# A change to a kernel

A Trainium2 kernel in raw Bass. Each change is traced through the code before it is run; then its result is given, and at the end why.

## The inputs

From the reference program:

~~~python
kernel_name = 'mk_conv_seq_d2_conv_nchw512_r4_c5bf84'
~~~

The reference program's inputs, by name, type and shape:

~~~text
x: float32 [8, 128, 32, 32]
L0_conv_ln1_g: float32 [128]
L0_conv_ln1_b: float32 [128]
L0_conv_in_w: float32 [384, 128]
L0_conv_in_b: float32 [384]
L0_conv_out_w: float32 [128, 128]
L0_conv_out_b: float32 [128]
L0_conv_ln2_g: float32 [128]
L0_conv_ln2_b: float32 [128]
L0_conv_fc1_w: float32 [256, 128]
L0_conv_fc1_b: float32 [256]
L0_conv_fc2_w: float32 [128, 256]
L0_conv_fc2_b: float32 [128]
L1_conv_wq: float32 [64, 128]
L1_conv_bq: float32 [64]
L1_conv_wk: float32 [64, 128]
L1_conv_bk: float32 [64]
L1_conv_wv: float32 [64, 128]
L1_conv_bv: float32 [64]
L1_conv_wo: float32 [128, 64]
L1_conv_bo: float32 [128]
~~~

## The kernel

This version passes the check below. Parts that the changes do not touch are left out, as marked.

~~~python
from contextlib import ExitStack
import concourse.bass as bass
from concourse import mybir
F32 = mybir.dt.float32
F32R = mybir.dt.float32r
BF16 = mybir.dt.bfloat16
ACT = mybir.ActivationFunctionType
ALU = mybir.AluOpType
AXIS_X = mybir.AxisListType.X
IMAGES, C, SIDE = 8, 128, 32
WIN = 8
KEYS = WIN * WIN
TOKENS = SIDE * SIDE
HALF = TOKENS // 2
WH = HALF // KEYS
# ... lines 16 to 19 left out
E = 64
# ... lines 21 to 23 left out
Q_, K_, O_, F1_, F2_ = 0, 1, 2, 3, 5
# ... lines 25 to 37 left out
    def follows(self, c):
        return not isinstance(self.i, int) or self.i + c >= 0
class Half:
    def __init__(self, loop, c):
        self.loop, self.c, self.par = loop, c, c % 2
    def n(self, back=0, times=1):
        return self.loop.number(2 * times, times * (self.c - back + 1))
    def of_parity(self, back=0, times=1):
        return self.loop.number(times, times * ((self.c - back) // 2 + 1))
    def follows(self, back):
        return not isinstance(self.loop.i, int) or 2 * self.loop.i + self.c - back >= 0
def build(nc, x, ln1_g, ln1_b, in_w, in_b, out_w, out_b, ln2_g, ln2_b, fc1_w, fc1_b, fc2_w, fc2_b,
          wq, bq, wk, bk, wv, bv, wo, bo, out):
    ctx = ExitStack()
    with ctx:
        def sb(name, shape, dt=F32):
            return ctx.enter_context(nc.sbuf_tensor(name, shape, dt))
        def sem(name):
            return ctx.enter_context(nc.semaphore(name))
        def sems(name, n):
            return [sem(f"{name}{k}") for k in range(n)]
# ... lines 59 to 66 left out
        G1, B1, G2, B2, INB, OUTB, FC1B, FC2B, BO, BQ = 0, 1, 2, 3, 4, 7, 8, 10, 11, 12
        kv_bias = sb("kv_bias", [128, 2 * E])
        wT = sb("wT", [128, 10, C])
# ... lines 70 to 76 left out
        head_a = sb("head_a", [128, 2])
        ident = sb("ident", [128, 128])
# ... lines 79 to 81 left out
        x_in = sb("x_in", [C, 2, HALF])
        x_res = sb("x_res", [C, 2, HALF])
# ... lines 84 to 87 left out
        xn = sb("xn", [C, HALF])
        xn_h = sb("xn_h", [C, HALF], F32R)
        xn_l = sb("xn_l", [C, HALF], F32R)
        q_h = sb("q_h", [C, HALF], F32R)
        q_l = sb("q_l", [C, HALF], F32R)
        k_h = sb("k_h", [C, HALF], F32R)
        k_l = sb("k_l", [C, HALF], F32R)
        v_tok = sb("v_tok", [128, PAIRS, C])
        qd_h = sb("qd_h", [C, 2, QUADS, HALF], F32R)
        qd_l = sb("qd_l", [C, 2, QUADS, HALF], F32R)
        kd_h = sb("kd_h", [C, 2, WH, 2, KEYS], F32R)
        kd_l = sb("kd_l", [C, 2, WH, 2, KEYS], F32R)
        vd = sb("vd", [128, 2, WH, 2, VB, QUADS])
        row_max = sb("row_max", [128, 2, HEADS])
        max_wide = sb("max_wide", [128, 2, HEADS, KEYS], BF16)
        probs = sb("probs", [128, 2, 2, QUADS, KEYS])
        inv_sum = sb("inv_sum", [128, HEADS])
        o_tok = sb("o_tok", [128, PAIRS, C])
        o_h = sb("o_h", [C, HALF], F32R)
        o_l = sb("o_l", [C, HALF], F32R)
        y1 = sb("y1", [C, HALF])
        stats2 = sb("stats2", [128, 4, 6])
        mv2 = sb("mv2", [128, 4, 2])
        rstd2 = sb("rstd2", [128, 4])
        yn_tok = sb("yn_tok", [128, 4, C])
        yn_h = sb("yn_h", [C, HALF], F32R)
        yn_l = sb("yn_l", [C, HALF], F32R)
        hid = sb("hid", [128, 2, HALF])
        hid_h = sb("hid_h", [128, 2, HALF], F32R)
        hid_l = sb("hid_l", [128, 2, HALF], F32R)
        y2 = sb("y2", [C, HALF])
        y2_h = sb("y2_h", [C, 2, HALF], F32R)
        y2_l = sb("y2_l", [C, 2, HALF], F32R)
        kv_tok = sb("kv_tok", [128, 2, 4, 2 * E])
        kvT = sb("kvT", [E, E])
        bT = sb("bT", [E, C])
        mT = sb("mT", [C, C])
        m_h = sb("m_h", [C, C], F32R)
        m_l = sb("m_l", [C, C], F32R)
        d_col = sb("d_col", [C, 1])
        out_sb = sb("out_sb", [C, 2, HALF])
# ... lines 129 to 133 left out
        p_a = [bank("p_a0"), bank("p_a1")]
        p_c = [bank("p_c0"), bank("p_c1")]
        p_d = bank("p_d")
        w_dma = sem("w_dma")
        const_set, ident_set, const_ready = sem("const_set"), sem("ident_set"), sem("const_ready")
        wT_ready, wT_kept, bias_ready, bias_kept = sem("wT_ready"), sem("wT_kept"), sem("bias_ready"), sem("bias_kept")
        ob_ready, ob_kept, w_scaled, w_high, w_ready = (
            sem("ob_ready"), sem("ob_kept"), sem("w_scaled"), sem("w_high"), sem("w_ready"))
        x_dma = sems("x_dma", 2)
        x_res_set = sem("x_res_set")
        xT_ready, ln1_stats, ln1_mv, ln1_var, ln1_rstd, xn_tok_set = (
            sem("xT_ready"), sem("ln1_stats"), sem("ln1_mv"), sem("ln1_var"), sem("ln1_rstd"), sem("xn_tok_set"))
        xnT_ready, xn_high, xn_low, xn_full = sem("xnT_ready"), sem("xn_high"), sem("xn_low"), sem("xn_full")
        q_ready, q_high, q_low, k_ready, k_high, k_low = (
# ... lines 148 to 154 stand in the diff
        oT_ready, o_high, o_low, proj_ready, y1_ready = (
            sem("oT_ready"), sem("o_high"), sem("o_low"), sem("proj_ready"), sem("y1_ready"))
        yT_ready, ln2_stats, ln2_mv, ln2_var, ln2_rstd, yn_tok_set = (
            sem("yT_ready"), sem("ln2_stats"), sem("ln2_mv"), sem("ln2_var"), sem("ln2_rstd"), sem("yn_tok_set"))
        ynT_ready, yn_high, yn_low = sem("ynT_ready"), sem("yn_high"), sem("yn_low")
        fc1_ready, hid_high, hid_full, hid_low = sems("fc1_ready", 2), sems("hid_high", 2), sems("hid_full", 2), sems("hid_low", 2)
        fc2_ready, y2_ready, y2_high, y2_low = sem("fc2_ready"), sem("y2_ready"), sem("y2_high"), sem("y2_low")
        kv_ready, kv_kept = sem("kv_ready"), sem("kv_kept")
        kvT_ready, kvT_kept, bT_ready, bT_kept = sem("kvT_ready"), sem("kvT_kept"), sem("bT_ready"), sem("bT_kept")
        mT_ready, mT_kept, m_high, m_low, d_kept = sem("mT_ready"), sem("mT_kept"), sem("m_high"), sem("m_low"), sem("d_kept")
        fin_ready, fin_kept = sems("fin_ready", 2), sems("fin_kept", 2)
        out_dma = sems("out_dma", 2)
        exp_table, silu_table = sem("exp_table"), sem("silu_table")
        pool_waits, pe_waits, dve_waits = sem("pool_waits"), sem("pe_waits"), sem("dve_waits")
        W_LOADS = 20
        def col(k, n=1, rows=128):
            return cols[0:rows, k:k + n]
        def in_windows(half, v):
            return half.rearrange("p (v win row c) -> p v win row c", v=2, win=4, row=WIN)[:, v]
        def in_rows(half, v):
            return half.rearrange("p (v row win c) -> p v win row c", v=2, row=WIN, win=4)[:, v]
# ... lines 176 to 189 left out
        def _(sp):
# ... lines 191 to 194 left out
            x_rows = x.rearrange("b c (h row) win -> b h c (row win)", h=2)
            def load_x(h):
                src = x_rows[h.loop.number(1, h.c // 2), h.par]
# ... lines 198 to 201 left out
                sp.dma_start(x_in[:, h.par, :], src).then_inc(x_dma[h.par], 16)
# ... lines 203 to 212 left out
            with nc.allow_non_contiguous_dma(reason="biases and gains, one element per partition"):
                load(col(INB, 3), column(in_b, 3))
                load(col(FC1B, 2), column(fc1_b, 2))
                for k, v in ((G1, ln1_g), (B1, ln1_b), (G2, ln2_g), (B2, ln2_b), (OUTB, out_b),
                             (FC2B, fc2_b), (BO, bo)):
                    load(col(k), column(v))
                load(col(BQ, rows=E), column(bq))
            load(kv_bias[:, 0:E], bass.AP(bk.tensor, 0, [[0, 128], [1, E]]))
            load(kv_bias[:, E:2 * E], bass.AP(bv.tensor, 0, [[0, 128], [1, E]]))
            def spread_q(h):
# ... lines 223 to 225 left out
                for j in range(QUADS):
                    head_pair = slice(32 * j, 32 * j + 32)
                    sp.dma_start(qd_h[head_pair, h.par, j, :].bitcast(F32), q_h[head_pair, :].bitcast(F32)).then_inc(q_high_dma, 16)
                sp.wait_ge(q_low, h.n())
                for j in range(QUADS):
                    head_pair = slice(32 * j, 32 * j + 32)
                    sp.dma_start(qd_l[head_pair, h.par, j, :].bitcast(F32), q_l[head_pair, :].bitcast(F32)).then_inc(q_low_dma, 16)
            def spread_v(h):
# ... lines 234 to 236 left out
                slot = vd[:, h.par].rearrange("row (p win) a d j -> row p win a (d j)", win=2)
                for a in range(2):
                    for win in range(2):
                        sp.dma_start(slot[64 * a:64 * a + 64, :, win, a, 0:KEYS],
                                     v_tok[64 * win:64 * win + 64, :, 64 * a:64 * a + 64]).then_inc(v_dma, 16)
            def store(loop, c):
                for half in range(2):
                    dst = out.rearrange("b c (h row) win -> b h c (row win)", h=2)[loop.number(1, c), half]
# ... lines 245 to 269 left out
        def _(pool):
            pool.memset(ident[:], 0.0).then_inc(ident_set, 1)
            pool.wait_ge(ident_set, 1)
            pool.affine_select(out=ident[:], in_=ident[:], compare_op=ALU.not_equal, fill=1.0, base=0,
                               pattern=[[-1, 128]], channel_multiplier=1).then_inc(ident_set, 1)
            pool.wait_ge(ident_set, 2)
            pool.tensor_scalar(neg_ident[:], ident[:], -1.0, None, ALU.mult).then_inc(const_ready, 1)
# ... lines 277 to 279 left out
            def residual(h):
                pool.wait_ge(x_dma[h.par], h.of_parity(times=16))
                if h.follows(2):
                    pool.wait_ge(y1_ready, h.n(2))
                waited()
                for v in range(2):
                    last = pool.tensor_scalar(in_windows(x_res[:, h.par, :], v), in_rows(x_in[:, h.par, :], v),
                                              out_b2[:, 0:1], None, ALU.add)
                last.then_inc(x_res_set, 1)
            def rstd(h, mv, mv_set, var_set, out_, out_set, read):
# ... lines 290 to 293 left out
                pool.tensor_scalar(out_[:], mv[:, :, 1], EPS, None, ALU.add).then_inc(var_set, 1)
                pool.wait_ge(var_set, h.n())
                pool.tensor_tensor(out_[:], out_[:], minus_half[:], ALU.pow).then_inc(out_set, 1)
            def hidden_low(h, t):
                pool.wait_ge(hid_high[t], h.n())
                pool.wait_ge(hid_full[t], h.n())
                if h.follows(1):
                    pool.wait_ge(fc2_ready, h.n(1))
                pool.tensor_tensor(hid_l[:, t], hid[:, t], hid_h[:, t].bitcast(F32), ALU.subtract).then_inc(hid_low[t], 1)
            def y2_low_part(h):
                pool.wait_ge(y2_high, h.n())
                pool.tensor_tensor(y2_l[:, h.par], y2[:], y2_h[:, h.par].bitcast(F32), ALU.subtract).then_inc(y2_low, 1)
# ... lines 306 to 314 left out
            def step(loop, b, with_a, with_next, with_c, with_tail):
# ... lines 316 to 318 left out
                if with_c:
                    rstd2_of(c)
                if with_a:
# ... lines 322 to 324 left out
                if with_c:
# ... lines 326 to 340 left out
        def _(pe):
            def three_passes(dst, blocks, moving):
                passes = [(weight, moving_part) for (b_h, b_l), (m_h, m_l) in zip(blocks, moving)
                          for weight, moving_part in ((b_h, m_h), (b_h, m_l), (b_l, m_h))]
                for k, (weight, moving_part) in enumerate(passes):
                    last = pe.matmul(dst, weight, moving_part, start=k == 0, stop=k == len(passes) - 1)
                return last
            def weights(b):
                return wh[:, b, :], wl[:, b, :]
            def load_weights():
# ... lines 351 to 355 left out
                for k, weight in enumerate(blocks):
                    pe.transpose(banks[k // 4][:, C * (k % 4):C * (k % 4) + C], weight, ident[:])
                pe.transpose(p_attn[0:E, C:2 * C], wo_rows[:], ident[:]).then_inc(wT_ready, 1)
                pe.wait_ge(wT_kept, 1)
                for k, (b, v) in enumerate(((0, B1), (1, B1), (2, B1), (4, B2), (5, B2))):
                    last = pe.matmul(p_d[:, k:k + 1], wT[:, b, :], col(v), start=True, stop=True)
                last.then_inc(bias_ready, 1)
                pe.wait_ge(bias_kept, 1)
                pe.matmul(p_d[:, 8:9], wT[:, 3, :], qkv_b[:, 2:3], start=True, stop=True).then_inc(ob_ready, 1)
            def a_transpose(h):
                pe.wait_ge(x_dma[h.par], h.of_parity(times=16))
                if h.follows(1):
                    pe.wait_ge(v_kept, h.n(1))
                for t in range(4):
                    last = pe.transpose(p_a[0][:, C * t:C * t + C], x_in[:, h.par, C * t:C * t + C], ident[:])
                last.then_inc(xT_ready, 1)
            def a_back(h):
                pe.wait_ge(xn_tok_set, h.n())
                if h.follows(1):
                    pe.wait_ge(k_high, h.n(1))
                if h.follows(1):
                    pe.wait_ge(k_low, h.n(1))
                for t in range(4):
                    last = pe.transpose(p_a[1][:, C * t:C * t + C], xn_tok[:, t, :], ident[:])
                last.then_inc(xnT_ready, 1)
            def a_q(h):
                pe.wait_ge(xn_high, h.n())
                pe.wait_ge(xn_low, h.n())
                three_passes(p_a[0][:], [weights(Q_)], [(xn_h[:], xn_l[:])]).then_inc(q_ready, 1)
            def a_k(h):
                pe.wait_ge(xn_full, h.n())
                three_passes(p_a[1][:], [weights(K_)], [(xn_h[:], xn_l[:])]).then_inc(k_ready, 1)
            def a_v(h):
                pe.wait_ge(q_high, h.n())
                pe.wait_ge(q_low, h.n())
                for p in range(PAIRS):
                    last = pe.matmul(p_a[0][:, C * p:C * p + C], xn[:, C * p:C * p + C], wv_cols[:],
                                     start=True, stop=True)
                last.then_inc(v_ready, 1)
# ... lines 395 to 401 stand in the diff
                    pe.wait_ge(max_ready[p - 1], h.n())
                for j in range(QUADS):
                    for win, rows in ((1, 2 * KEYS), (0, KEYS)):
                        last = pe.matmul(p_score[0:rows, 2 * KEYS * j:2 * KEYS * (j + 1)],
                                         qd_h[:, h.par, j, 2 * KEYS * p:2 * KEYS * p + rows],
                                         kd_h[:, h.par, 2 * p + win], start=True, stop=True)
                last.then_inc(score_ready[p], 1)
            def b_scoreT(h, p):
                pe.wait_ge(max_wide_ready[p], h.n())
                if p == 0:
                    pe.wait_ge(q_low_dma, h.n(times=16 * QUADS))
                    pe.wait_ge(kd_ready, h.n())
                    if h.follows(1):
                        pe.wait_ge(probs_ready[PAIRS - 1], h.n(1))
                else:
                    pe.wait_ge(probs_ready[p - 1], h.n())
                dst = p_scoreT[:].rearrange("row (win j q) -> row win j q", win=2, j=QUADS)
# ... lines 419 to 421 left out
                for win in range(2):
                    window = 2 * p + win
                    for k, (kd, qd) in enumerate(((kd_h, qd_h), (kd_h, qd_l), (kd_l, qd_h))):
                        last = pe.matmul(dst[:, win], kd[:, h.par, window], qd[:, h.par, :, KEYS * window:KEYS * (window + 1)],
                                         start=False, stop=win == 1 and k == 2, skip_group_check=True)
                last.then_inc(scoreT_ready[p], 1)
            def b_attn(h, p):
                pe.wait_ge(probs_ready[p], h.n())
                if p == 0:
                    pe.wait_ge(v_dma, h.n(times=16 * 4))
                    if h.follows(1):
                        pe.wait_ge(o_tok_ready[PAIRS - 1], h.n(1))
                else:
                    pe.wait_ge(o_tok_ready[p - 1], h.n())
                for win in range(2):
                    for j in range(QUADS):
                        last = pe.matmul(p_attn[64 * win:64 * win + 64, 2 * VB * j:2 * VB * (j + 1)],
                                         probs[:, p % 2, win, j, :],
                                         vd[:, h.par, 2 * p + win, :, :, j].rearrange("row a d -> row (a d)"),
                                         start=True, stop=True)
                last.then_inc(attn_ready[p], 1)
# ... lines 443 to 485 stand in the diff
                pe.wait_ge(kv_kept, loop.number(2, 2 * c + 2))
                if loop.follows(c - 1):
                    pe.wait_ge(fin_kept[1], loop.image(c - 1))
                for n in range(8):
                    tile = kv_tok[:, n // 4, n % 4]
                    last = pe.matmul(p_d[0:E, 0:E], tile[:, E:2 * E], tile[:, 0:E], start=n == 0, stop=n == 7)
                last.then_inc(kvT_ready, 1)
            def d_bT(loop, c):
                pe.wait_ge(kvT_kept, loop.image(c))
                pe.sem_inc(pe_waits, 1)
                pe.matmul(p_d[0:E, 0:C], kvT[:], wT[0:E, 9, :], start=True, stop=True).then_inc(bT_ready, 1)
            def d_mT(loop, c):
                pe.wait_ge(bT_kept, loop.image(c))
                pe.matmul(p_d[:, 0:C], wq_rows[:], bT[:], start=True, stop=True)
                pe.matmul(p_d[:, C:C + 1], bT[:], col(BQ, rows=E), start=True, stop=True).then_inc(mT_ready, 1)
            def d_final(loop, c, half):
# ... lines 502 to 508 left out
                three_passes(p_d[:], [(m_h[:], m_l[:])], [(y2_h[:, half], y2_l[:, half])]).then_inc(fin_ready[half], 1)
            def prologue(loop):
                a = loop.half(0)
                pe.wait_ge(ident_set, 2)
                a_transpose(a)
                load_weights()
                a_back(a)
                pe.wait_ge(w_ready, 1)
                a_q(a)
                a_k(a)
                a_v(a)
                a_transpose(loop.half(1))
            def step(loop, b, with_a, with_next, with_c, with_tail, with_d):
                a, next_a, c, tail = loop.half(b.c + 1), loop.half(b.c + 2), loop.half(b.c - 1), loop.half(b.c - 2)
# ... lines 523 to 544 stand in the diff
                    d_kvT(loop, -1)
                if with_a:
                    a_k(a)
                b_attn(b, 1)
                if with_a:
                    a_v(a)
                if with_d:
                    d_bT(loop, -1)
                b_scoreT(b, 2)
                if with_d:
                    d_mT(loop, -1)
                if with_next:
# ... lines 557 to 565 stand in the diff
                    c_fc1(c, 1)
                if with_d:
                    d_final(loop, -1, 1)
                b_attn(b, 3)
            def step_even(loop, more, c):
                step(loop, loop.half(0), True, more, c, c, False)
            def step_odd(loop, more, d):
                step(loop, loop.half(1), more, more, True, d, d)
            def epilogue(loop):
                c = loop.half(1)
                c_fc2(loop.half(0))
                c_transpose(c)
                c_kv(loop.half(0))
                c_project(c)
                c_yT(c)
# ... lines 581 to 592 left out
        def _(act):
            def load_exp_table(h):
                if h.follows(1):
                    act.wait_ge(exp_table, h.n(1))
                act.activation(table_sink[:, 0:1], ident[:, 0:1], ACT.Exp).then_inc(exp_table, 1)
            def load_silu_table(h):
                if h.follows(1):
                    act.wait_ge(silu_table, h.n(1))
                act.activation(table_sink[:, 1:2], ident[:, 0:1], ACT.Silu).then_inc(silu_table, 1)
            def a_xn(h):
                act.wait_ge(xnT_ready, h.n())
                if h.follows(1):
                    act.wait_ge(q_ready, h.n(1))
                if h.follows(1):
                    act.wait_ge(v_ready, h.n(1))
                for dst, done in ((xn_h, xn_high), (xn, xn_full)):
                    for v in range(2):
                        last = act.activation(in_windows(dst[:], v), in_rows(p_a[1][:], v), ACT.Copy)
                    last.then_inc(done, 1)
            def a_q(h):
                act.wait_ge(q_ready, h.n())
                if h.follows(1):
                    act.wait_ge(q_high_dma, h.n(1, times=16 * QUADS))
                act.activation(q_h[:], p_a[0][:], ACT.Identity, bias=qkv_b[:, 0:1]).then_inc(q_high, 1)
# ... lines 617 to 633 stand in the diff
                    act.wait_ge(v_dma, h.n(1, times=16 * 4))
                act.activation(v_tok[:], p_a[0][:], ACT.Copy).then_inc(v_kept, 1)
            def b_exp(h, p):
                act.wait_ge(scoreT_ready[p], h.n())
                if p < 2:
                    if h.follows(1):
                        act.wait_ge(attn_ready[p + 2], h.n(1))
                else:
                    act.wait_ge(attn_ready[p - 2], h.n())
                act.activation(probs[:, p % 2], p_scoreT[:].rearrange("row (win j q) -> row win j q", win=2, j=QUADS),
                               ACT.Exp, scale=SCORE_SCALE).then_inc(probs_ready[p], 1)
            def b_widen(h, p):
                act.wait_ge(max_ready[p], h.n())
                act.wait_ge(scoreT_ready[p - 2], h.n())
                act.activation(max_wide[:, p % 2], row_max[:, p % 2].unsqueeze(2).to_broadcast([128, HEADS, KEYS]),
                               ACT.Copy).then_inc(max_wide_ready[p], 1)
            def c_y2(h):
                act.wait_ge(y2_ready, h.n())
                if h.follows(2):
                    act.wait_ge(fin_ready[h.par], h.of_parity(2))
                act.activation(y2_h[:, h.par], y2[:], ACT.Copy).then_inc(y2_high, 1)
            def c_o(h):
# ... lines 656 to 667 stand in the diff
                    act.wait_ge(fc2_ready, h.n(1))
                if h.follows(1):
                    act.wait_ge(hid_low[t], h.n(1))
                act.activation(hid_h[:, t], p_c[t][:], ACT.Silu, bias=fc1_b2[:, t:t + 1]).then_inc(hid_high[t], 1)
                act.activation(hid[:, t], p_c[t][:], ACT.Silu, bias=fc1_b2[:, t:t + 1]).then_inc(hid_full[t], 1)
            def d_out(loop, c, half):
                act.wait_ge(fin_ready[half], loop.image(c))
                if loop.follows(c - 1):
                    act.wait_ge(out_dma[half], loop.image(c - 1, times=16))
                for v in range(2):
                    last = act.activation(in_rows(out_sb[:, half, :], v), in_windows(p_d[:], v), ACT.Identity,
                                          bias=d_col[:, 0:1])
                last.then_inc(fin_kept[half], 1)
            def prologue(loop):
                a = loop.half(0)
                act.wait_ge(ident_set, 2)
                act.wait_ge(const_ready, 4)
                act.wait_ge(bias_kept, 1)
# ... lines 686 to 692 stand in the diff
                if with_c:
                    c_o(c)
                load_exp_table(b)
                if with_a:
                    a_xn(a)
                b_exp(b, 0)
                b_widen(b, 2)
                if with_tail:
                    c_y2(tail)
                if with_a:
                    a_q(a)
# ... lines 704 to 719 stand in the diff
                    c_silu(c, 0)
                    c_silu(c, 1)
                if with_d:
                    d_out(loop, -1, 1)
            def step_even(loop, more, c):
                step(loop, loop.half(0), True, more, c, c, False)
            def step_odd(loop, more, d):
                step(loop, loop.half(1), more, more, True, d, d)
            def epilogue(loop):
                c = loop.half(1)
                c_y2(loop.half(0))
                c_o(c)
                c_yn(c)
                c_silu(c, 0)
# ... lines 734 to 739 left out
        def _(dve):
# ... lines 741 to 748 left out
            heads = ident[:].rearrange("p (j a d) -> p a j d", j=QUADS, a=2)
            for a in range(2):
                dve.tensor_reduce(head_a[:, a:a + 1], heads[:, a], mybir.AxisListType.XY, ALU.add).then_inc(const_ready, 1)
            def load_weights():
                dve.wait_ge(wT_ready, 1)
                dve.tensor_copy(wT[:, 0:4, :], p_score[:])
                dve.tensor_copy(wT[:, 4:8, :], p_scoreT[:])
                dve.tensor_copy(wT[0:E, 9, :], p_attn[0:E, C:2 * C])
                dve.tensor_copy(wT[:, 8, :], p_attn[:, 0:C]).then_inc(wT_kept, 1)
                dve.wait_ge(bias_ready, 1)
                dve.tensor_tensor(fc1_b2[:], p_d[:, 3:5], col(FC1B, 2), ALU.add)
                dve.tensor_tensor(qkv_b[:], p_d[:, 0:3], col(INB, 3), ALU.add).then_inc(bias_kept, 1)
                dve.wait_ge(wT_kept, 1)
                dve.tensor_scalar(w_full[:, Q_:K_ + 1, :], wT[:, 0:2, :], col(G1), None, ALU.mult)
                dve.tensor_copy(w_full[:, O_, :], wT[:, 3, :])
                dve.tensor_scalar(w_full[:, F1_:F1_ + 2, :], wT[:, 4:6, :], col(G2), None, ALU.mult)
                dve.tensor_scalar(wv_cols[:].rearrange("p (a d j) -> p a d j", a=2, d=DH),
                                  wT[:, 2, :].rearrange("p (j a d) -> p a d j", j=QUADS, a=2), col(G1), None, ALU.mult)
                dve.tensor_copy(w_full[:, F2_:F2_ + 2, :], wT[:, 6:8, :]).then_inc(w_scaled, 1)
# ... lines 768 to 770 left out
                dve.tensor_tensor(wl[:], w_full[:], wh[:].bitcast(F32), ALU.subtract).then_inc(w_ready, 1)
                dve.wait_ge(ob_ready, 1)
                dve.tensor_tensor(out_b2[:], p_d[:, 8:9], col(OUTB), ALU.add).then_inc(ob_kept, 1)
# ... lines 774 to 785 left out
            def normalise(h, dst, src, mv, rstd, rstd_set, done, read):
# ... lines 787 to 789 left out
                for t in range(4):
                    last = dve.tensor_scalar(dst[:, t, :], src[:, C * t:C * t + C], mv[:, t, 0:1], rstd[:, t:t + 1],
                                             ALU.subtract, ALU.mult)
# ... lines 793 to 797 left out
            def a_xn(h):
# ... lines 799 to 801 left out
                for v in range(2):
                    last = dve.tensor_tensor(in_windows(xn_l[:], v), in_rows(p_a[1][:], v),
                                             in_windows(xn_h[:].bitcast(F32), v), ALU.subtract)
                last.then_inc(xn_low, 1)
            def a_q(h):
                dve.wait_ge(q_high, h.n())
                if h.follows(1):
                    dve.wait_ge(q_low_dma, h.n(1, times=16 * QUADS))
                dve.scalar_tensor_tensor(q_l[:], p_a[0][:], qkv_b[:, 0:1], q_h[:].bitcast(F32),
                                         ALU.add, ALU.subtract).then_inc(q_low, 1)
            def a_k(h):
                dve.wait_ge(k_high, h.n())
                if h.follows(1):
                    dve.wait_ge(kd_ready, h.n(1))
                dve.scalar_tensor_tensor(k_l[:], p_a[1][:], qkv_b[:, 1:2], k_h[:].bitcast(F32),
                                         ALU.add, ALU.subtract).then_inc(k_low, 1)
            def a_k_low_blocks(h):
# ... lines 819 to 821 left out
                for a in range(2):
                    last = dve.tensor_scalar(kd_l[:, h.par, :, a, :],
                                             k_l[:].bitcast(F32).rearrange("p (win k) -> p win k", k=KEYS),
                                             head_a[:, a:a + 1], None, ALU.mult)
                last.then_inc(kd_ready, 1)
            def b_max(h, p):
                dve.wait_ge(score_ready[p], h.n())
                if p < 2:
                    if h.follows(1):
                        dve.wait_ge(max_wide_ready[p + 2], h.n(1))
                else:
                    dve.wait_ge(max_wide_ready[p - 2], h.n())
                dve.tensor_reduce(row_max[:, p % 2], p_score[:].rearrange("row (h k) -> row h k", h=HEADS), AXIS_X, ALU.max
                                  ).then_inc(max_ready[p], 1)
            def b_widen_first(h, p):
# ... lines 837 to 839 left out
                dve.tensor_copy(max_wide[:, p], row_max[:, p].unsqueeze(2).to_broadcast([128, HEADS, KEYS])
                                ).then_inc(max_wide_ready[p], 1)
            def b_norm(h, p):
                dve.wait_ge(attn_ready[p], h.n())
                if p == 0:
                    if h.follows(1):
                        dve.wait_ge(oT_ready, h.n(1))
                heads = p_attn[:, 0:HEADS * VB].rearrange("row (h d) -> row h d", h=HEADS)
                dve.reciprocal(inv_sum[:], heads[:, :, DH]).then_inc(inv_ready[p], 1)
                dve.wait_ge(inv_ready[p], h.n())
                dve.tensor_tensor(o_tok[:, p, :].rearrange("row (h d) -> row h d", h=HEADS), heads[:, :, 0:DH],
                                  inv_sum[:].unsqueeze(2).to_broadcast([128, HEADS, DH]), ALU.mult
                                  ).then_inc(o_tok_ready[p], 1)
            def c_o(h):
# ... lines 854 to 884 stand in the diff
                dve.tensor_scalar(kvT[:], p_d[0:E, 0:E], 1.0 / TOKENS, None, ALU.mult).then_inc(kvT_kept, 1)
            def d_bT(loop, c):
                dve.wait_ge(bT_ready, loop.image(c))
                dve.tensor_copy(bT[:], p_d[0:E, 0:C]).then_inc(bT_kept, 1)
            def d_mT(loop, c):
                dve.wait_ge(mT_ready, loop.image(c))
                if loop.follows(c - 1):
                    dve.wait_ge(fin_ready[1], loop.image(c - 1))
                if loop.follows(c - 1):
                    dve.wait_ge(fin_kept[1], loop.image(c - 1))
                dve.tensor_tensor(mT[:], p_d[:, 0:C], ident[:], ALU.add).then_inc(mT_kept, 1)
                dve.tensor_tensor(d_col[:], p_d[:, C:C + 1], col(BO), ALU.add).then_inc(d_kept, 1)
                dve.wait_ge(mT_kept, loop.image(c))
                dve.tensor_copy(m_h[:], mT[:]).then_inc(m_high, 1)
                dve.wait_ge(m_high, loop.image(c))
                dve.tensor_tensor(m_l[:], mT[:], m_h[:].bitcast(F32), ALU.subtract).then_inc(m_low, 1)
            def prologue(loop):
                a = loop.half(0)
                a_stats(a)
                load_weights()
                a_norm(a)
                a_xn(a)
                a_q(a)
                a_k(a)
                a_k_low_blocks(a)
                a_stats(loop.half(1))
                a_norm(loop.half(1))
            def step(loop, b, with_a, with_next, with_c, with_tail, with_d):
                a, next_a, c, tail = loop.half(b.c + 1), loop.half(b.c + 2), loop.half(b.c - 1), loop.half(b.c - 2)
                b_max(b, 0)
                b_widen_first(b, 0)
                if with_c:
# ... lines 917 to 945 stand in the diff
                if with_next:
                    a_stats(next_a)
                if with_c:
                    c_yn(c)
                b_norm(b, 2)
                if with_a:
                    a_k_low_blocks(a)
                if with_next:
                    a_norm(next_a)
                b_norm(b, 3)
            def step_even(loop, more, c):
                step(loop, loop.half(0), True, more, c, c, False)
            def step_odd(loop, more, d):
                step(loop, loop.half(1), more, more, True, d, d)
            def epilogue(loop):
# ... lines 961 to 964 left out
                c_y1(c)
                c_stats(c)
                c_norm(c)
# ... lines 968 to 991 left out
~~~

## The check

Each version is built for the chip and then run in the instruction-level simulator with its race detector on. The run must end, and the outputs must be finite and agree with the reference within bounds. A version can fail by a data race, a semaphore race, a deadlock, NaN or inf, wrong values, a read of memory that it has not written, or a refusal by the build. The simulator fills memory that was never written with NaN and refuses most reads of bytes that still belong to an earlier tile.

## Change 1, to the kernel above

~~~diff
--- before.py
+++ after.py
@@ -148,7 +148,7 @@
             sem("q_ready"), sem("q_high"), sem("q_low"), sem("k_ready"), sem("k_high"), sem("k_low"))
         v_ready, v_kept = sem("v_ready"), sem("v_kept")
         q_high_dma, q_low_dma, v_dma = sem("q_high_dma"), sem("q_low_dma"), sem("v_dma")
-        kd_high, kd_ready = sem("kd_high"), sem("kd_ready")
+        kd_high, kd_ready = sems("kd_high", 2), sem("kd_ready")
         score_ready, max_ready, max_wide_ready = sems("score_ready", 4), sems("max_ready", 4), sems("max_wide_ready", 4)
         scoreT_ready, probs_ready = sems("scoreT_ready", 4), sems("probs_ready", 4)
         attn_ready, inv_ready, o_tok_ready = sems("attn_ready", 4), sems("inv_ready", 4), sems("o_tok_ready", 4)
@@ -395,7 +395,8 @@
             def b_score(h, p):
                 if p == 0:
                     pe.wait_ge(q_high_dma, h.n(times=16 * QUADS))
-                    pe.wait_ge(kd_high, h.n())
+                    pe.wait_ge(kd_high[0], h.n())
+                    pe.wait_ge(kd_high[1], h.n())
                     if h.follows(1):
                         pe.wait_ge(max_ready[PAIRS - 1], h.n(1))
                 else:
@@ -443,43 +444,44 @@
             def c_transpose(h):
                 pe.wait_ge(o_tok_ready[PAIRS - 1], h.n())
                 if h.follows(1):
-                    pe.wait_ge(hid_high[1], h.n(1))
-                if h.follows(1):
-                    pe.wait_ge(hid_full[1], h.n(1))
+                    pe.wait_ge(hid_high[0], h.n(1))
+                if h.follows(1):
+                    pe.wait_ge(hid_full[0], h.n(1))
                 for p in range(PAIRS):
-                    last = pe.transpose(p_c[1][:, C * p:C * p + C], o_tok[:, p, :], ident[:])
+                    last = pe.transpose(p_c[0][:, C * p:C * p + C], o_tok[:, p, :], ident[:])
                 last.then_inc(oT_ready, 1)
             def c_project(h):
                 pe.wait_ge(o_high, h.n())
                 pe.wait_ge(o_low, h.n())
-                three_passes(p_c[1][:], [weights(O_)], [(o_h[:], o_l[:])]).then_inc(proj_ready, 1)
+                three_passes(p_c[0][:], [weights(O_)], [(o_h[:], o_l[:])]).then_inc(proj_ready, 1)
             def c_yT(h):
                 pe.wait_ge(y1_ready, h.n())
-                if h.follows(1):
-                    pe.wait_ge(kv_kept, h.n(1))
                 for t in range(4):
                     last = pe.transpose(p_c[0][:, C * t:C * t + C], y1[:, C * t:C * t + C], ident[:])
                 last.then_inc(yT_ready, 1)
             def c_back(h):
                 pe.wait_ge(yn_tok_set, h.n())
                 for t in range(4):
-                    last = pe.transpose(p_c[1][:, C * t:C * t + C], yn_tok[:, t, :], ident[:])
+                    last = pe.transpose(p_c[0][:, C * t:C * t + C], yn_tok[:, t, :], ident[:])
                 last.then_inc(ynT_ready, 1)
             def c_fc1(h, t):
                 pe.wait_ge(yn_high, h.n())
                 pe.wait_ge(yn_low, h.n())
+                if t == 1:
+                    if h.follows(1):
+                        pe.wait_ge(kv_kept, h.n(1))
                 three_passes(p_c[t][:], [weights(F1_ + t)], [(yn_h[:], yn_l[:])]).then_inc(fc1_ready[t], 1)
             def c_fc2(h):
                 pe.wait_ge(hid_high[0], h.n())
                 pe.wait_ge(hid_low[0], h.n())
                 pe.wait_ge(hid_high[1], h.n())
                 pe.wait_ge(hid_low[1], h.n())
-                three_passes(p_c[0][:], [weights(F2_), weights(F2_ + 1)],
+                three_passes(p_c[1][:], [weights(F2_), weights(F2_ + 1)],
                              [(hid_h[:, t], hid_l[:, t]) for t in range(2)]).then_inc(fc2_ready, 1)
             def c_kv(h):
                 pe.wait_ge(y2_ready, h.n())
                 for t in range(4):
-                    last = pe.matmul(p_c[0][:, C * t:C * t + C], y2[:, C * t:C * t + C], wT[:, 8, :],
+                    last = pe.matmul(p_c[1][:, C * t:C * t + C], y2[:, C * t:C * t + C], wT[:, 8, :],
                                      start=True, stop=True)
                 last.then_inc(kv_ready, 1)
             def d_kvT(loop, c):
@@ -523,22 +525,22 @@
                 b_score(b, 0)
                 if with_c:
                     c_transpose(c)
+                if with_a:
+                    a_back(a)
                 b_score(b, 1)
-                if with_a:
-                    a_back(a)
                 b_scoreT(b, 0)
+                if with_c:
+                    c_project(c)
+                b_score(b, 2)
                 if with_tail:
                     c_fc2(tail)
-                b_score(b, 2)
-                if with_c:
-                    c_project(c)
+                b_attn(b, 0)
+                if with_c:
+                    c_yT(c)
+                if with_a:
+                    a_q(a)
                 if with_tail:
                     c_kv(tail)
-                b_attn(b, 0)
-                if with_a:
-                    a_q(a)
-                if with_c:
-                    c_yT(c)
                 b_scoreT(b, 1)
                 b_score(b, 3)
                 if with_d:
@@ -557,9 +559,9 @@
                     a_transpose(next_a)
                 if with_c:
                     c_back(c)
+                b_attn(b, 2)
                 if with_d:
                     d_final(loop, -1, 0)
-                b_attn(b, 2)
                 b_scoreT(b, 3)
                 if with_c:
                     c_fc1(c, 0)
@@ -617,17 +619,16 @@
             def a_k(h):
                 act.wait_ge(k_ready, h.n())
                 if h.follows(1):
-                    act.wait_ge(kd_high, h.n(1))
+                    act.wait_ge(kd_high[0], h.n(1))
+                if h.follows(1):
+                    act.wait_ge(kd_high[1], h.n(1))
                 act.activation(k_h[:], p_a[1][:], ACT.Identity, bias=qkv_b[:, 1:2]).then_inc(k_high, 1)
-            def a_k_blocks(h):
+            def a_k_block(h, a):
                 if h.follows(2):
                     act.wait_ge(scoreT_ready[PAIRS - 1], h.n(2))
                 act.wait_ge(k_high, h.n())
-                for a in range(2):
-                    last = act.activation(kd_h[:, h.par, :, a, :],
-                                          k_h[:].bitcast(F32).rearrange("p (win k) -> p win k", k=KEYS),
-                                          ACT.Copy, scale=head_a[:, a:a + 1])
-                last.then_inc(kd_high, 1)
+                act.activation(kd_h[:, h.par, :, a, :], k_h[:].bitcast(F32).rearrange("p (win k) -> p win k", k=KEYS),
+                               ACT.Copy, scale=head_a[:, a:a + 1]).then_inc(kd_high[a], 1)
             def a_v(h):
                 act.wait_ge(v_ready, h.n())
                 if h.follows(1):
@@ -656,12 +657,12 @@
                 act.wait_ge(oT_ready, h.n())
                 if h.follows(1):
                     act.wait_ge(proj_ready, h.n(1))
-                act.activation(o_h[:], p_c[1][:], ACT.Copy).then_inc(o_high, 1)
+                act.activation(o_h[:], p_c[0][:], ACT.Copy).then_inc(o_high, 1)
             def c_yn(h):
                 act.wait_ge(ynT_ready, h.n())
                 if h.follows(1):
                     act.wait_ge(fc1_ready[1], h.n(1))
-                act.activation(yn_h[:], p_c[1][:], ACT.Copy).then_inc(yn_high, 1)
+                act.activation(yn_h[:], p_c[0][:], ACT.Copy).then_inc(yn_high, 1)
             def c_silu(h, t):
                 act.wait_ge(fc1_ready[t], h.n())
                 if h.follows(1):
@@ -686,7 +687,8 @@
                 a_xn(a)
                 a_q(a)
                 a_k(a)
-                a_k_blocks(a)
+                a_k_block(a, 0)
+                a_k_block(a, 1)
                 a_v(a)
             def step(loop, b, with_a, with_next, with_c, with_tail, with_d):
                 a, next_a, c, tail = loop.half(b.c + 1), loop.half(b.c + 2), loop.half(b.c - 1), loop.half(b.c - 2)
@@ -704,16 +706,15 @@
                 b_exp(b, 1)
                 if with_a:
                     a_k(a)
+                    a_k_block(a, 0)
+                    a_v(a)
+                    a_k_block(a, 1)
+                b_exp(b, 2)
                 b_widen(b, 3)
-                if with_a:
-                    a_v(a)
-                b_exp(b, 2)
                 if with_c:
                     c_yn(c)
                 if with_d:
                     d_out(loop, -1, 0)
-                if with_a:
-                    a_k_blocks(a)
                 b_exp(b, 3)
                 load_silu_table(b)
                 if with_c:
@@ -854,31 +855,31 @@
                 dve.wait_ge(o_high, h.n())
                 if h.follows(1):
                     dve.wait_ge(proj_ready, h.n(1))
-                dve.tensor_tensor(o_l[:], p_c[1][:], o_h[:].bitcast(F32), ALU.subtract).then_inc(o_low, 1)
+                dve.tensor_tensor(o_l[:], p_c[0][:], o_h[:].bitcast(F32), ALU.subtract).then_inc(o_low, 1)
             def c_y1(h):
                 dve.wait_ge(proj_ready, h.n())
                 dve.wait_ge(x_res_set, h.n())
                 if h.follows(1):
                     dve.wait_ge(y2_ready, h.n(1))
-                dve.tensor_tensor(y1[:], p_c[1][:], x_res[:, h.par, :], ALU.add).then_inc(y1_ready, 1)
+                dve.tensor_tensor(y1[:], p_c[0][:], x_res[:, h.par, :], ALU.add).then_inc(y1_ready, 1)
             def c_stats(h):
                 statistics(h, p_c[0], yT_ready, stats2, ln2_stats, mv2, ln2_mv, yn_tok_set)
             def c_norm(h):
                 normalise(h, yn_tok, p_c[0], mv2, rstd2, ln2_rstd, yn_tok_set, ynT_ready)
             def c_yn(h):
                 dve.wait_ge(yn_high, h.n())
-                dve.tensor_tensor(yn_l[:], p_c[1][:], yn_h[:].bitcast(F32), ALU.subtract).then_inc(yn_low, 1)
+                dve.tensor_tensor(yn_l[:], p_c[0][:], yn_h[:].bitcast(F32), ALU.subtract).then_inc(yn_low, 1)
             def c_y2(h):
                 dve.wait_ge(fc2_ready, h.n())
                 if h.follows(1):
                     dve.wait_ge(y2_low, h.n(1))
                 dve.wait_ge(y1_ready, h.n())
-                dve.scalar_tensor_tensor(y2[:], p_c[0][:], col(FC2B), y1[:], ALU.add, ALU.add).then_inc(y2_ready, 1)
+                dve.scalar_tensor_tensor(y2[:], p_c[1][:], col(FC2B), y1[:], ALU.add, ALU.add).then_inc(y2_ready, 1)
             def c_kv(h):
                 dve.wait_ge(kv_ready, h.n())
                 if h.follows(2):
                     dve.wait_ge(kvT_ready, h.of_parity(2))
-                dve.tensor_tensor(kv_tok[:, h.par], p_c[0][:].rearrange("row (t e) -> row t e", t=4),
+                dve.tensor_tensor(kv_tok[:, h.par], p_c[1][:].rearrange("row (t e) -> row t e", t=4),
                                   kv_bias[:].unsqueeze(1).to_broadcast([128, 4, 2 * E]), ALU.add).then_inc(kv_kept, 1)
             def d_kvT(loop, c):
                 dve.wait_ge(kvT_ready, loop.image(c))
@@ -917,29 +918,29 @@
                     c_o(c)
                 b_max(b, 1)
                 b_widen_first(b, 1)
+                if with_c:
+                    c_y1(c)
+                b_max(b, 2)
                 if with_a:
                     a_xn(a)
                 if with_tail:
                     c_y2(tail)
-                b_max(b, 2)
-                if with_c:
-                    c_y1(c)
+                b_norm(b, 0)
+                if with_c:
+                    c_stats(c)
+                if with_a:
+                    a_q(a)
                 if with_tail:
                     c_kv(tail)
-                b_norm(b, 0)
-                if with_c:
-                    c_stats(c)
-                if with_a:
-                    a_q(a)
                 b_max(b, 3)
                 if with_d:
                     d_kvT(loop, -1)
                 if with_a:
                     a_k(a)
+                if with_c:
+                    c_norm(c)
                 if with_d:
                     d_bT(loop, -1)
-                if with_c:
-                    c_norm(c)
                 b_norm(b, 1)
                 if with_d:
                     d_mT(loop, -1)
~~~

### Trace

1. Hunks in the diff's order.
- Semaphores: `kd_high` becomes two, `sems("kd_high", 2)`.
- PE `b_score`: for p == 0 it waits on both `kd_high[0]` and `kd_high[1]`.
- PE `c_transpose`, `c_project`, `c_back`: bank `p_c[1]` becomes `p_c[0]`. The transpose's waits move from `hid_high[1]`/`hid_full[1]` to index 0.
- PE `c_yT`: loses its `kv_kept` wait. `c_fc1` gains it for t == 1.
- PE `c_fc2`, `c_kv`: `p_c[0]` becomes `p_c[1]`.
- PE step order: `a_back` moves before `b_score(b, 1)`. `c_project` precedes `b_score(b, 2)` and `c_fc2(tail)` follows it. Then come `b_attn(b, 0)`, `c_yT`, `a_q`, `c_kv(tail)`. Later `b_attn(b, 2)` moves before `d_final`.
- ACT: `a_k` waits on both `kd_high`. `a_k_blocks` is split into `a_k_block(h, a)`. `c_o`, `c_yn` read `p_c[0]`. In the prologue and step the blocks move up next to `a_k` and `a_v`, and `b_widen(b, 3)` follows `b_exp(b, 2)`.
- DVE: `c_o`, `c_y1`, `c_yn` read `p_c[0]`; `c_y2`, `c_kv` read `p_c[1]`.
- DVE step order: `c_y1(c)`, `b_max(b, 2)`, `a_xn(a)`, `c_y2(tail)`, `b_norm(b, 0)`, `c_stats(c)`, `a_q(a)`, `c_kv(tail)`, `b_max(b, 3)`. `c_norm` moves before `d_bT`.

2. `kd_high`. Each semaphore receives one increment per half from `.then_inc(kd_high[a], 1)`, and the waits use `h.n()` or `h.n(1)`, which also count halves. For half 0 of image 0, `h.n()` is number(2, 1) = 1, met by the prologue's two blocks. `b_score` needs both, so both a-slices of `kd_h` have landed before it reads. Overwriting the parity slot waits for `scoreT_ready[PAIRS - 1]` of h-2, the last PE reader of that slot. The lines 819 to 821 are left out, so their waits cannot be read. One more semaphore gives about 120 in the printed declarations, under the 256 on the core, of which some are reserved.

3. Bank `p_c[0]`. Does each write follow the last reader?
- `c_transpose(h)` overwrites fc1 tile 0 of h-1, read by both Silu activations; `hid_high[0]` and `hid_full[0]` at `h.n(1)` cover them.
- `c_project` waits on `o_high` and `o_low`, the two readers of the transpose.
- `c_yT` waits on `y1_ready`, the reader of the projection.
- `c_back` waits on `yn_tok_set`, raised by the normalisation.
- `c_fc1(h, 0)` waits on `yn_high` and `yn_low`.

Every printed reader is covered.

4. Bank `p_c[1]`. `c_fc2` follows two Silu reads of fc1 tile 1. It waits `hid_high[1]` and `hid_low[1]`, and the pool raises `hid_low[1]` only after `pool.wait_ge(hid_full[t], h.n())`, so the second read is covered through the pool. `c_kv` waits on `y2_ready`, the reader of fc2. `c_fc1(h, 1)` waits on `kv_kept` at `h.n(1)`, the reader of kv. The wait removed from `c_yT` guarded a bank that kv no longer uses.

5. ACT order. `b_exp(b, 2)` waits on `scoreT_ready[2]` and `attn_ready[0]`. PE's `b_scoreT(b, 2)` needs `max_wide_ready[2]` and `probs_ready[1]`, both raised earlier on ACT. Only `b_scoreT(b, 3)` needs `max_wide_ready[3]`, and on PE it comes after `b_attn(b, 2)`, which needs `probs_ready[2]`. ACT's `a_v` waits for PE's `a_v`, which precedes `b_scoreT(b, 2)`. The ACT moves create no cycle among these.

6. DVE order. Can `c_y1(c)` run before `c_y2(tail)`? Its lines are:
`dve.wait_ge(proj_ready, h.n())`, `dve.wait_ge(x_res_set, h.n())`, `if h.follows(1): dve.wait_ge(y2_ready, h.n(1))`.
The only printed increment of `y2_ready` is in DVE `c_y2`, `...y1[:], ALU.add, ALU.add).then_inc(y2_ready, 1)`. The step sets `c = loop.half(b.c - 1)` and `tail = loop.half(b.c - 2)`, so the half one before c is exactly tail.

7. The first trips by number.
- Image 0, even step (b = 0): c would be half -1, which does not exist at the start.
- Image 0, odd step (b = 1): c is half 0 and `follows(1)` evaluates 2·0 + 0 - 1 = -1, false. No wait is issued, and the first tail does not exist yet. `c_y1` runs and `y1_ready` becomes 1; `y2_ready` is 0.
- Image 1, even step: b.c = 0, c has c = -1 (global half 1), tail has c = -2 (global half 0). `follows(1)` gives 2·1 - 1 - 1 = 0, true. `c.n(1)` is number(2, -1 - 1 + 1) = 2·1 - 1 = 1, so the wait is `y2_ready >= 1`. No `c_y2` has run, so the value is 0.

8. Is anything else able to supply that increment? `c_y2(tail)` for global half 0 stands later in the same DVE stream, after `c_y1(c)`, `b_max(b, 2)` and `a_xn(a)`. The DVE sequencer cannot pass its own wait; the Trainium skill describes the VectorE queue as strict FIFO. In the old order `c_y2(tail)` came before `c_y1(c)`, so the same wait closed at once. The wait itself is real: `c_y1` overwrites the single `y1` buffer that `c_y2(tail)` still reads, and the diff keeps the wait.

9. A middle trip has the same shape: image i, even step, needs 2i - 1 while only 2i - 2 have been counted. The last trip is never reached. The hang spreads: without DVE, `y1_ready` and `max_ready[2]` stop, so PE stops at `c_yT` or `b_score(b, 3)`.

10. Remaining places. PE's `c_yT(c)` before `c_kv(tail)` is possible only once `y1_ready` arrives, which this hang prevents. `c_norm` before `d_bT` on DVE does not hold back PE's `d_kvT`, which precedes both. The new `a_k_block` operands keep the engine, shape and dtype of the old activation, so no build rule is newly touched.

11. Weighing: the bank swap and `kd_high` split are covered by the printed waits. The DVE reorder puts a wait for `y2_ready` ahead of its only producer on the same engine, certain on every schedule from the second image onward. No earlier race was found in image 0's steps. The forecast is a deadlock.

Verdict before the run: it deadlocks (chance of passing: 2 in 100).

### Result

The version deadlocked.

~~~text
DeadlockException: Deadlock detected!
simulate(): machine quiescent with 15 timeline(s) still parked — deadlock:
  Core 0: DVE waits for an instruction of its own.
  The program has branches, so an instruction said to be still to come may never run.
  Core 0: DVE is stuck at I-2466 (TensorTensor, kernel.py:864): y2_ready (Sem195) is 0 and must be >= 1. DVE I-2481 (TensorScalarPtr, kernel.py:877) would add 1, but comes 9 instructions after this wait, on the same engine; 5 more instructions would add to it.
  Core 0: ACT is stuck at I-1930 (EventSemaphore, just before kernel.py:649): max_ready2 (Sem146) is 2 and must be >= 3. DVE I-2469 (TensorReduce, kernel.py:835) would add 1, but comes 2 instructions after I-2466, where DVE is stuck; 3 more instructions would add to it.
  Core 0: SP is stuck at I-149 (EventSemaphore, just before ker
~~~

## Trying a fix

Steps 6 to 8 found this fault. The message's DVE I-2466 is `c_y1(c)` waiting for `y2_ready` >= 1 at 0; I-2481, 9 instructions later, is `c_y2(tail)`. The repair here puts that producer first and keeps the guard on `y1`. The message is cut in SP's line.

~~~diff
--- before.py
+++ after.py
@@ -919,4 +919,6 @@
                 b_max(b, 1)
                 b_widen_first(b, 1)
+                if with_tail:
+                    c_y2(tail)
                 if with_c:
                     c_y1(c)
@@ -924,6 +926,4 @@
                 if with_a:
                     a_xn(a)
-                if with_tail:
-                    c_y2(tail)
                 b_norm(b, 0)
                 if with_c:
~~~

`c_y2(tail)` needs `fc2_ready`. PE reaches `c_fc2(tail)` after `b_score(b, 2)`, which needs only `max_ready[1]`, and after `c_project(c)`, whose `o_high` and `o_low` come earlier. Neither needs `c_y1(c)` or `b_max(b, 2)`, so no new cycle shows. ACT's `b_widen(b, 2)` then gets `max_ready[2]`. The remaining risk is a fault hidden by the hang, in the left-out Pool or epilogue lines. Chance of passing: 88 in 100.

The patched version passed the check.

The run confirms that with `c_y2(tail)` ahead of `c_y1(c)` the check passes; the patched version was not run on a chip. The patch cures the fault and keeps the wait that guards `y1`. It still runs `c_y1(c)` ahead of `b_max(b, 2)` and `a_xn(a)`, as the change does; its place ahead of `c_y2(tail)` is given up, which the wait never allowed. The pair could also stand after `b_max(b, 2)`, untested. The try named the left-out Pool and epilogue lines only as a risk.

## Why change 1 failed

An engine cannot pass its own wait, so an increment that stands later in the same stream can never close it. The rule comes from the code and from the deadlock message. Before the change the DVE step ran `c_y2(tail)` ahead of `c_y1(c)`, and that order alone protected these lines.

A chip would hang too (not run); the Trainium skill's page on debugging hangs lists unsatisfiable semaphore waits as a cause.

The trace in hindsight. Steps 6 to 8 decided it, and they hold.

Step 1, "In the prologue and step the blocks move up", is false for the prologue: there `a_k_blocks(a)` already stood between `a_k(a)` and `a_v(a)`, and it is only split in place. The forecast does not rest on it.

Step 5, "Only `b_scoreT(b, 3)` needs `max_wide_ready[3]`", is false: `b_max` for p = 1 also waits on it through `dve.wait_ge(max_wide_ready[p + 2], h.n(1))`. That is for the previous half, so no cycle follows.

Step 9, "PE stops at `c_yT` or `b_score(b, 3)`", is too loose: with c present, `c_yT` stands earlier on PE, so `b_score(b, 3)` cannot be reached first.

Step 3's `yn_tok_set` claim rested partly on left-out lines of `normalise`. The patched version keeps the bank swap and the `kd_high` split and passes, which settles those doubts for the check.

To carry over. When a reorder moves a block on one engine, look up the producer of each semaphore the block waits on; if the needed increment now comes later on that same engine, compute the wait's value on the first trip where it is active.
